# A change to a kernel

A Trainium2 kernel in raw Bass. Each change is traced through the code before it is run; then its result is given, and at the end why.

## The inputs

From the reference program:

~~~python
kernel_name = 'mk_macaron_d1_jaxref_r8_b5c540'
~~~

The reference program's inputs, by name, type and shape:

~~~text
L0_attn_hidden_states: float32 [2, 1024, 128]
L0_attn_in_proj_w: float32 [128, 512]
L0_attn_conv_w: float32 [256, 4]
L0_attn_conv_b: float32 [256]
L0_attn_x_proj_w: float32 [256, 96]
L0_attn_dt_proj_w: float32 [64, 256]
L0_attn_dt_bias: float32 [256]
L0_attn_A_log: float32 [256, 16]
L0_attn_D_param: float32 [256]
L0_attn_out_proj_w: float32 [256, 128]
L0_ffn_Wg: float32 [128, 8]
L0_ffn_bg: float32 [8]
L0_ffn_W1: float32 [8, 128, 512]
L0_ffn_b1: float32 [8, 512]
L0_ffn_W2: float32 [8, 512, 128]
L0_ffn_b2: float32 [8, 128]
L0_ffn_gamma: float32 [128]
L0_ffn_beta: float32 [128]
~~~

## The kernel

This version passes the check below. Parts that the changes do not touch are left out, as marked.

~~~python
from contextlib import ExitStack
import concourse.bass as bass
from concourse import mybir
F32 = mybir.dt.float32
F32R = mybir.dt.float32r
ALU = mybir.AluOpType
ACT = mybir.ActivationFunctionType
AX = mybir.AxisListType.X
P = 128
UT = 512
TT = UT // P
# ... lines 12 to 45 stand in the diff
def macaron(nc, hidden, in_w, conv_w, conv_b, xp_w, dt_w, dt_b, a_log, d_par, out_w,
            Wg, bg, W1, b1, W2, b2, gamma, beta, cw_dram, bc_dram, out):
    NB, L, D = hidden.shape
    E, _, DFF = W1.shape
    M = DFF // P
    DI = in_w.shape[1] // 2
    H = DI // P
    NS = a_log.shape[1]
    KC = conv_w.shape[1]
    R = dt_w.shape[0]
    NU = len(UNITS)
# ... lines 57 to 59 left out
    ROWS = NB1 + 3 * H + E
# ... lines 61 to 63 left out
    UNIT_TILES = [n for _, _, n in UNITS]
    UNIT_AT = [sum(UNIT_TILES[:u]) for u in range(NU)]
    GOES_ON = [any(UNITS[i][0] == UNITS[u][0] for i in range(u)) for u in range(NU)]
    LEAVES = [any(UNITS[i][0] == UNITS[u][0] for i in range(u + 1, NU)) for u in range(NU)]
    BEFORE = [max((i for i in range(u) if UNITS[i][0] == UNITS[u][0]), default=None) for u in range(NU)]
    CLEARED = [not GOES_ON[u] and any(GOES_ON[:u]) for u in range(NU)]
    def halos(u):
        return sum(GOES_ON[i] + CLEARED[i] + LEAVES[i] for i in range(u))
    def carries(u, n):
        return NS * sum(LEAVES[:u]) + n
    def width(u):
        return P * UNIT_TILES[u]
# ... lines 76 to 79 left out
    def tiles(k):
        return sum(UNIT_TILES[u] for u in units_of(k))
# ... lines 82 to 87 left out
    AT = sorted(TICKS * k + t for k, ts in PAIR_TICKS.items() for t in ts)
    def pairs_before(tick):
        return sum(1 for x in AT if x < tick) + sum(n for k, n in GAP.items() if TICKS * k <= tick)
    def pairs_at(k, t):
        tick = TICKS * k + t
        return range(pairs_before(tick), pairs_before(tick) + AT.count(tick))
# ... lines 94 to 102 stand in the diff
    def w1_use(k, e, m):
        return USES * k + QUARTER * (e // 2) + e % 2 * M + m
    def w2_use(k, e):
        return USES * k + QUARTER * (e // 2) + 2 * M + e % 2
    with ExitStack() as ctx:
        def sb(name, shape, dt=F32):
            return ctx.enter_context(nc.sbuf_tensor(name, shape, dt))
        def sem(name):
            return ctx.enter_context(nc.semaphore(name))
        def flat(ap):
            return ap.rearrange("p a b -> p (a b)")
        w1_hi = sb("w1_hi", [P, E, DFF], F32R)
        w1_lo = sb("w1_lo", [P, E, DFF], F32R)
# ... lines 116 to 123 stand in the diff
        gamma_h = sb("gamma_h", [P, D])
# ... lines 125 to 131 stand in the diff
        tri = sb("tri", [P, E, E])
        b1_col = cols[:, 0:NB1]
        convb_col = cols[:, NB1:NB1 + H]
        dtb_col = cols[:, NB1 + H:NB1 + 2 * H]
        dpar_col = cols[:, NB1 + 2 * H:NB1 + 3 * H]
        b2_col = cols[:, NB1 + 3 * H:ROWS]
# ... lines 138 to 142 left out
        on = sb("on", [P, TT, D])
# ... lines 144 to 148 left out
        f_mv = sb("f_mv", [P, TT, 2])
        f_rs = sb("f_rs", [P, TT])
        f_nm = sb("f_nm", [P, TT])
        o_st = sb("o_st", [P, TT, 6])
        o_mv = sb("o_mv", [P, TT, 2])
        o_rs = sb("o_rs", [P, TT])
        o_nm = sb("o_nm", [P, TT])
        m_st = sb("m_st", [P, TT, 6])
        m_mv = sb("m_mv", [P, TT, 2])
        m_rs = sb("m_rs", [P, TT])
        m_nm = sb("m_nm", [P, TT])
# ... lines 160 to 165 left out
        diff = flat(on[:, :, :])[:, 0:TT * E * E].rearrange("p (a m) -> p a m", a=TT)
        ties = flat(on[:, :, :])[:, TT * E * E:2 * TT * E * E].rearrange("p (a m) -> p a m", a=TT)
# ... lines 168 to 183 stand in the diff
        y_acc = sb("y_acc", [P, H, UT])
        decay = sb("decay", [P, DEC, UT])
        bc = sb("bc", [P, BCR, 2, UT])
        seen = sb("seen", [P, 2, UT])
        state = sb("state", [P, 2, UT])
# ... lines 189 to 197 stand in the diff
        dtu = [ctx.enter_context(nc.psum_tensor(f"dtu{i}", [P, UT], F32)) for i in range(H)]
        drive = ctx.enter_context(nc.psum_tensor("drive", [P, UT], F32))
# ... lines 200 to 202 left out
        ld_vec = sem("ld_vec")
        ld_mamba = sem("ld_mamba")
# ... lines 205 to 210 stand in the diff
        scaled = sem("scaled")
        f_stat = sem("f_stat")
        f_moment = sem("f_moment")
        rstd_f = sem("rstd_f")
# ... lines 215 to 231 left out
        o_moment = sem("o_moment")
        rstd_o = sem("rstd_o")
        applied_o = sem("applied_o")
        affine = sem("affine")
        ffn_added = sem("ffn_added")
        stored = sem("stored")
        m_stat = sem("m_stat")
        m_moment = sem("m_moment")
        rstd_m = sem("rstd_m")
        applied_m = sem("applied_m")
        xm_turned = sem("xm_turned")
# ... lines 243 to 263 stand in the diff
        driven = sem("driven")
        scanned = sem("scanned")
# ... lines 266 to 270 left out
        carried_p = sem("carried_p")
        y_gated = sem("y_gated")
# ... lines 273 to 279 stand in the diff
            return xs[:, UNIT_AT[u]:UNIT_AT[u] + UNIT_TILES[u], :]
        block = ctx.enter_context(nc.Block())
        @block.sync
        def _(sp):
            def unit_rows(t, u):
                b, at, n = UNITS[u]
                return t[b, P * at:P * at + P * n].rearrange("(r p) d -> p r d", p=P)
            sp.dma_start(x_unit(0), unit_rows(hidden, 0)).then_inc(ld_x[0], 16)
            sp.dma_start(rows[0:NB1, :], b1.rearrange("e (m p) -> (e m) p", p=P)).then_inc(ld_vec, 16)
# ... lines 289 to 291 left out
            sp.dma_start(rows[NB1 + 3 * H:ROWS, :], b2).then_inc(ld_vec, 16)
            sp.dma_start(bg_sb[:, :], bg.rearrange("(a e) -> a e", a=1).to_broadcast([P, E])).then_inc(ld_vec, 16)
            sp.dma_start(wg_in, Wg).then_inc(ld_vec, 16)
            for e in range(E):
                sp.dma_start(w1_in[e], W1[e]).then_inc(ld_w1[e], 16)
# ... lines 297 to 302 stand in the diff
            sp.dma_start(dtw_sb[:, :], dt_w).then_inc(ld_mamba, 16)
            sp.dma_start(wout_sb[:, :, :], out_w.rearrange("(h p) n -> p h n", p=P)).then_inc(ld_mamba, 16)
            def store_gates(k):
                sp.wait_ge(cwT_made, k + 1)
                sp.dma_start(cw_dram[k % 2, :, 0:tokens(k)], cwT[:, 0:tokens(k)]).then_inc(cw_stored, 16)
                sp.wait_ge(cw_stored, 16 * k + 16)
            def spread(k, j):
                wait(sp, gate_done, E * k + 2 * (j - 2) + 2)
                n = tokens(k)
                src = cw_dram[k % 2, 2 * j:2 * j + 2, 0:n].rearrange("(a e) c -> a e c", a=1).to_broadcast([P, 2, n])
                sp.dma_start(cwB[:, j % 2, :, 0:n], src).then_inc(cw_spread[j % 2], 16)
            def store_bc(u):
                sp.wait_ge(xdbl_read, 2 * u + 2)
                sp.dma_start(bc_dram[u, :, 0:width(u)], bc_rows[:, 0:width(u)]).then_inc(bc_stored, 16)
# ... lines 317 to 322 stand in the diff
                sp.dma_start(bc[:, q % BCR, :, 0:width(u)], src).then_inc(bc_loaded[q % BCR], 16)
            def load_ahead(qs):
# ... lines 325 to 327 left out
            def store(k):
                sp.wait_ge(ffn_added, k + 1)
                for u in units_of(k):
                    sp.dma_start(unit_rows(out, u), x_unit(u)).then_inc(stored, 16)
# ... lines 332 to 344 left out
                    for u, _ in front_steps(k, t, ("low",)):
# ... lines 346 to 353 left out
            sp.wait_ge(stored, 16 * NU)
        @block.gpsimd
        def _(pool):
            g = nc.gpsimd
            g.memset(ident[:, :], 0.0).then_inc(pool_setup, 1)
            pool.wait_ge(pool_setup, 1)
# ... lines 360 to 369 stand in the diff
                g.tensor_scalar(nm[:, :], flat(mv[:, :, 0:1]), -1.0, None, ALU.mult).then_inc(done, 1)
                pool.wait_ge(done, 4 * k + 2)
                g.tensor_tensor(rs[:, :], rs[:, :], mhalf[:, :], ALU.pow).then_inc(done, 1)
                pool.wait_ge(done, 4 * k + 3)
                g.tensor_tensor(nm[:, :], nm[:, :], rs[:, :], ALU.mult).then_inc(done, 1)
            def pair(q):
                u, n = q // NS, q % NS
# ... lines 377 to 382 stand in the diff
                wait(pool, added0, q)
                g.tensor_tensor(y_acc[:, 0, 0:w], first[:, 0, 0:w], seen[:, q % 2, 0:w], ALU.add).then_inc(added0, 1)
                pool.wait_ge(scanned, H * q + 2)
                wait(pool, added1, q)
                if LEAVES[u]:
                    g.tensor_copy(carry[:, UNITS[u][0], 1, n:n + 1], state[:, q % 2, w - 1:w]).then_inc(carried_p, 1)
                g.tensor_tensor(seen_p[:, 0:w], state[:, q % 2, 0:w], bc[:, q % BCR, 1, 0:w], ALU.mult).then_inc(seen_p_made, 1)
                pool.wait_ge(seen_p_made, q + 1)
# ... lines 391 to 397 stand in the diff
                g.tensor_tensor(zs[:, u % 2, 1, 0:w], zs[:, u % 2, 1, 0:w], y_acc[:, 1, 0:w], ALU.mult).then_inc(y_gated, 1)
            def pairs(qs):
                for q in qs:
                    pair(q)
                    if q % NS == NS - 1:
                        m_gate(q // NS)
            def add_expert(k, e):
# ... lines 405 to 409 left out
                else:
                    pool.wait_ge(acc_added, ADDS * k + e - 1)
                    g.tensor_tensor(acc[:, 0:w], acc[:, 0:w], gated[:, e % 2, 0:w], ALU.add).then_inc(acc_added, 1)
            def out_affine(k):
# ... lines 414 to 416 left out
                gb = gamma_h[:, :].rearrange("p (a d) -> p a d", a=1).to_broadcast([P, tiles(k), D])
                bb = beta_h[:, :].rearrange("p (a d) -> p a d", a=1).to_broadcast([P, tiles(k), D])
                o = on[:, 0:tiles(k), :]
# ... lines 420 to 425 stand in the diff
                        add_expert(k - 1, E - 1)
                    rstd(k, f_mv, f_rs, f_nm, f_moment, rstd_f)
                    pairs(pairs_gap(k))
                for t in range(TICKS):
                    if t == 0 and k >= 1 and k not in GAP:
                        add_expert(k - 1, E - 1)
                    if t == (3 if k in GAP else 2) and k >= 1:
                        rstd(k - 1, o_mv, o_rs, o_nm, o_moment, rstd_o)
                    if t == 4 and k >= 1:
                        out_affine(k - 1)
                    if k == K:
                        continue
                    if t % 4 == 0 and t > 0:
                        add_expert(k, t // 2 - 1)
                    if t % 4 == 3 and t > 3:
                        add_expert(k, t // 2 - 1)
                    for u, _ in front_steps(k, t, ("stats",)):
                        rstd(u, m_mv, m_rs, m_nm, m_moment, rstd_m)
                    for i, _ in pre_steps(k, t, ("norm",)):
                        rstd(i, f_mv, f_rs, f_nm, f_moment, rstd_f)
                    pairs(pairs_at(k, t))
        @block.vector
        def _(dve):
            v = nc.vector
            def split(hi, lo, src, count):
                v.tensor_copy(hi, src).then_inc(split_made, 1)
                dve.wait_ge(split_made, 2 * count + 1)
                v.tensor_tensor(lo, src, hi.bitcast(F32), ALU.subtract).then_inc(split_made, 1)
            def ln_stats(src, count, st, mv, stat, moment, done):
                for j in range(count):
                    last = v.bn_stats(st[:, j, :], src(j))
                last.then_inc(stat, 1)
                dve.wait_ge(stat, done + 1)
                for j in range(count):
                    last = v.bn_aggr(mv[:, j, :], st[:, j, :])
# ... lines 461 to 476 left out
            def route_top(k):
# ... lines 478 to 480 left out
                v.tensor_tensor(lg[:, 0:a, :], f_bank[:, 0:a * E].rearrange("p (a e) -> p a e", e=E), bgw,
                                ALU.add).then_inc(route, 1)
# ... lines 483 to 485 left out
                v.tensor_tensor(sh[:, 0:a, :], lg[:, 0:a, :], wide(top, a), ALU.subtract).then_inc(route, 1)
            def route_rest(k):
                a = tiles(k)
                mine = lg[:, 0:a, :].rearrange("p a (e b) -> p a e b", b=1).to_broadcast([P, a, E, E])
# ... lines 490 to 495 stand in the diff
                v.scalar_tensor_tensor(ti, d, 0.0, tr, ALU.is_equal, ALU.mult).then_inc(route, 1)
                dve.wait_ge(route, ROUTE * k + 5)
                v.scalar_tensor_tensor(d, d, 0.0, ti, ALU.is_gt, ALU.add).then_inc(route, 1)
                dve.wait_ge(route, ROUTE * k + 6)
                v.tensor_reduce(over[:, 0:a, :], d4, AX, ALU.add).then_inc(route, 1)
                dve.wait_ge(exps, k + 1)
                dve.wait_ge(route, ROUTE * k + 7)
                v.scalar_tensor_tensor(flat(num[:, 0:a, :]), flat(over[:, 0:a, :]), 2.0, flat(ex[:, 0:a, :]),
                                       ALU.is_lt, ALU.mult).then_inc(route, 1)
# ... lines 505 to 514 left out
                v.tensor_tensor(cw[:, 0:a, :], num[:, 0:a, :], wide(den, a), ALU.mult).then_inc(route, 1)
            def gate(k, e):
# ... lines 517 to 519 left out
                wait(dve, acc_added, ADDS * k + (max(1, e - 2) if e >= 2 else 0))
                v.scalar_tensor_tensor(gated[:, e % 2, 0:w], work[w2_use(k, e) % WB][:, 0:w], b2_col[:, e:e + 1],
                                       cwB[:, e // 2 % 2, e % 2, 0:w], ALU.add, ALU.mult).then_inc(gate_done, 1)
# ... lines 523 to 585 stand in the diff
            def pair(q):
                u, n = q // NS, q % NS
                w, b = width(u), UNITS[u][0]
# ... lines 589 to 640 left out
            v.tensor_copy(cols[:, :], m_bank[:, 0:ROWS]).then_inc(cols_made, 1)
            for e in range(E):
# ... lines 643 to 646 left out
                if e == 4:
                    route_rest(0)
# ... lines 649 to 658 stand in the diff
            for k in range(K + 1):
                if k in GAP and k >= 1:
                    gate(k - 1, E - 1)
                    if pairs_before(TICKS * k) == NQ:
# ... lines 663 to 669 left out
                for t in range(TICKS):
                    if t == 0 and k >= 1 and k not in GAP:
# ... lines 672 to 686 stand in the diff
                            pre_norm(i)
                        if step == "split":
# ... lines 689 to 695 left out
        def _(act):
            s = nc.scalar
# ... lines 698 to 704 stand in the diff
                w = tokens(k)
                use = w1_use(k, e, m)
                act.wait_ge(work_full, use + 1)
                if m == 0:
                    prior = w2_use(k, e - 2) if e >= 2 else w2_use(k - 1, e + E - 2)
                    wait(act, work_full, prior + 1)
                s.activation(hid[:, e % 2 * M + m, 0:w], work[use % WB][:, 0:w], ACT.Gelu,
                             bias=b1_col[:, e * M + m:e * M + m + 1]).then_inc(gelu_done, 1)
            def ln_apply(src, count, dst, rs, nm, done):
                for j in range(count):
                    last = s.activation(dst[:, j, :], src(j), ACT.Identity, scale=rs[:, j:j + 1], bias=nm[:, j:j + 1])
# ... lines 716 to 731 left out
            def cw_copy(k):
# ... lines 733 to 735 left out
                s.activation(cwT[:, 0:w], f_bank[0:E, 0:w], ACT.Copy).then_inc(cwT_made, 1)
            def out_apply(k):
                act.wait_ge(rstd_o, 4 * k + 4)
                if k >= 1:
                    act.wait_ge(ffn_added, k)
                if k + 1 < K:
                    act.wait_ge(route, ROUTE * (k + 1) + 7)
                ln_apply(lambda j: f_bank[:, j * D:(j + 1) * D], tiles(k), on, o_rs, o_nm, applied_o)
# ... lines 744 to 776 stand in the diff
                    wait(act, bc_stored, 16 * u)
                    ln_apply(lambda j: xs[:, UNIT_AT[u] + j, :], UNIT_TILES[u], xm, m_rs, m_nm, applied_m)
# ... lines 779 to 785 stand in the diff
                    x_half(u, 1)
                if step == "z0":
# ... lines 788 to 796 stand in the diff
                    s.activation(bc_rows[:, 0:w], m_bank[R:R + 2 * NS, 0:w], ACT.Copy).then_inc(xdbl_read, 1)
                if step == "dtr0":
# ... lines 799 to 826 stand in the diff
                    s.activation(decay[:, i % DEC, 0:w], dt[:, u % 2, h, 0:w], ACT.Exp,
                                 scale=a_neg[:, h, n:n + 1]).then_inc(decay_made, 1)
            def du(u):
                w = width(u)
                act.wait_ge(dtu_made, u + 1)
                for h in range(H):
                    last = s.activation(u_sb[:, h, 0:w], u_sb[:, h, 0:w], ACT.Copy, scale=dpar_col[:, h:h + 1])
                last.then_inc(du_made, 1)
            made, ready = [0], [0]
# ... lines 836 to 847 left out
            for k in range(K + 1):
# ... lines 849 to 854 left out
                for t in range(TICKS):
# ... lines 856 to 866 left out
                    until = TICKS * k + t // 4 * 4 + 8
                    ahead = pairs_before(until) - (GAP.get(k + 1, 0) if until == TICKS * k + TICKS else 0)
                    if t % 4 >= 2:
                        decays_to(ahead)
                    for m in range(M):
                        if t % 4 < 2:
# ... lines 873 to 884 stand in the diff
                            if step == "x_hi" and m == 1:
# ... lines 886 to 894 left out
        def _(pe):
            t_ = nc.tensor
            def three(dst, hi_w, lo_w, hi_x, lo_x):
                t_.matmul(dst, hi_w, hi_x, start=True, stop=False)
                t_.matmul(dst, hi_w, lo_x, start=False, stop=False)
                return t_.matmul(dst, lo_w, hi_x, start=False, stop=True)
# ... lines 901 to 921 left out
            def w2_(k, e, m):
# ... lines 923 to 929 left out
                last = t_.matmul(work[use % WB][:, 0:w], w2[:, e, m, :], hid[:, e % 2 * M + m, 0:w],
# ... lines 931 to 933 left out
            def turn_x(k):
# ... lines 935 to 938 left out
                for j in range(tiles(k)):
                    last = t_.transpose(f_bank[:, j * P:(j + 1) * P], xn[:, j, :], ident[:, :])
                last.then_inc(x_turned, 1)
            def logits(k):
                pe.wait_ge(x_lo_made, k + 1)
                for j in range(tiles(k)):
# ... lines 945 to 948 left out
                    last = t_.matmul(dst, xl, wg_hi[:, :], start=False, stop=True)
                last.then_inc(logits_made, 1)
            def turn_cw(k):
                pe.wait_ge(route, ROUTE * k + ROUTE)
                for j in range(tiles(k)):
                    last = t_.transpose(f_bank[0:E, j * P:(j + 1) * P], cw[:, j, :], ident[:, :])
                last.then_inc(cw_turned, 1)
            def turn_out(k):
# ... lines 957 to 959 left out
                for j in range(tiles(k)):
                    last = t_.transpose(f_bank[:, j * D:(j + 1) * D], acc[:, j * P:(j + 1) * P], ident[:, :])
                last.then_inc(out_turned, 1)
            def in_proj(u, i):
# ... lines 964 to 975 stand in the diff
                    pe.wait_ge(xdbl_read, 2 * u + 2)
                else:
                    pe.wait_ge(dt_read, 2 * u + 1)
                t_.matmul(m_bank[:, 0:w], dtw_sb[:, h * P:(h + 1) * P], dt_low[:, 0:w],
                          start=True, stop=True).then_inc(dt_made, 1)
            def front(u, step):
                w = width(u)
                if step == "turn":
                    pe.wait_ge(applied_m, u + 1)
                    if u >= 1:
                        pe.wait_ge(dt_read, 2 * u)
                    wait(pe, mamba_added, projected[0])
                    for j in range(UNIT_TILES[u]):
                        last = t_.transpose(m_bank[:, j * P:(j + 1) * P], xm[:, j, :], ident[:, :])
                    last.then_inc(xm_turned, 1)
                if step == "in0":
                    in_proj(u, 0)
                if step == "in1":
                    in_proj(u, 1)
                if step == "in2":
                    in_proj(u, 2)
# ... lines 997 to 1004 stand in the diff
                    last.then_inc(xdbl_made, 1)
                if step == "dt0":
                    dt_proj(u, 0)
                if step == "dt1":
                    dt_proj(u, 1)
            fronts, projected = [0], [0]
            def out_proj(u):
                pe.wait_ge(y_gated, 2 * u + 2)
                pe.wait_ge(dt_read, 2 * fronts[0])
                for j in range(UNIT_TILES[u]):
                    for h in range(H):
                        last = t_.matmul(m_bank[:, j * D:(j + 1) * D], zs[:, u % 2, h, j * P:(j + 1) * P], wout_sb[:, h, :],
# ... lines 1017 to 1028 left out
            for k in range(K + 1):
# ... lines 1030 to 1035 left out
                for t in range(TICKS):
                    for m in range(M):
# ... lines 1038 to 1042 left out
                        if k in GAP and (t, m) == ((0, 2) if k >= 1 else (1, 1)):
                            turn_cw(k)
                        if k >= 1 and (t, m) == ((2, 1) if k in GAP else (1, 2)):
# ... lines 1046 to 1056 stand in the diff
                                    turn_x(i)
                                if step == "logits":
# ... lines 1059 to 1084 left out
~~~

## The check

Each version is built for the chip and then run in the instruction-level simulator with its race detector on. The run must end, and the outputs must be finite and agree with the reference within bounds. A version can fail by a data race, a semaphore race, a deadlock, NaN or inf, wrong values, a read of memory that it has not written, or a refusal by the build. The simulator fills memory that was never written with NaN and refuses most reads of bytes that still belong to an earlier tile. The race detector takes semaphore waits and drains, with what follows from them, as order. Queue order serves between TensorE's matmuls and transposes, except in the row-tile case below; on another engine it does not order a compute instruction's write after an earlier compute instruction's read, whatever the distance. It also counts as data races, when nothing orders them, two engines on one PSUM bank and 32-partition quadrant, reads included; two matmuls from different row tiles of one tiling mode into one bank and quadrant; and two Pool instructions in which different Q7 cores both read or both write the same 16 partitions, the cores being counted from each operand's start partition. A wait on an engine's compute instruction covers its earlier compute instructions. Most reads of SBUF or PSUM bytes last written under another tensor's name are refused, padding included.

## Change 1, to the kernel above

~~~diff
--- before.py
+++ after.py
@@ -12,34 +12,27 @@
 EPS_LN = 1e-5
 EPS_GATE = 1e-8
 WB = 3
-DEC = 12
+DEC = 16
 BCR = 4
-HALF_LN2 = 0.34657359027997264
-LEAD = 0.28174657258139
-LN_QUARTER_LEAD = -2.653041652007189
-A1, A0 = 1.267423698171514, 1.1272198435930603
-B1, B0 = -0.7712079220645582, 2.0020421682902847
-UNITS = ((0, 0, 4), (1, 0, 4), (0, 4, 4), (1, 4, 4))
-SLOTS = ((1, (0,)), (1, (1,)), (1, (2,)), (1, (3,)), (2, (0,)), (2, (1,)), (2, (2,)), (2, (3,)))
+UNITS = ((0, 0, 2), (0, 2, 2), (1, 0, 4), (0, 4, 4), (1, 4, 4))
+SLOTS = ((1, (0,)), (1, (1,)), (1, (2,)), (1, (3,)), (1, (4,)), (2, (0, 1)), (2, (2,)), (2, (3,)), (2, (4,)))
 TICKS = 16
-PAIR_TICKS = {1: (14, 15),
-              2: (2, 3, 4, 6, 7, 8, 10, 11, 12, 14, 15, 16),
-              3: (2, 3, 4, 5, 6, 7, 8, 10, 11, 12, 14, 15, 16),
-              4: (2, 3, 4, 5, 6, 7, 8, 10, 11, 12, 14, 15),
-              5: (2, 3, 4, 6, 7, 8, 10, 11, 12, 14, 15),
-              6: (2, 3, 4, 6, 7, 8, 10, 11, 12, 14)}
-GAP = {0: 0, 5: 2, 6: 2, 7: 0}
+ELEVEN = (1, 2, 4, 5, 6, 8, 9, 10, 12, 13, 14)
+PAIR_TICKS = {1: (10, 11, 13, 14, 15),
+              2: tuple(range(16)),
+              3: tuple(range(13)) + (14, 15),
+              4: ELEVEN, 5: ELEVEN, 6: ELEVEN,
+              7: (1, 2, 4, 5, 6, 8, 9, 10, 12)}
+GAP = {0: 0, 7: 2, 8: 0}
 PRE = ("norm", "apply", "turn", "x_hi", "split", "logits", "top", "exp", "rest", "turn_cw", "cw_copy", "spread")
-EARLY = (5, 6, 7, 7, 8, 9, 10, 11, 12, 13, 13, 14)
-PRE_AT = {1: EARLY, 2: EARLY, 3: EARLY, 4: (8, 9, 10, 10, 11, 12, 13, 14, 15, 16, 16, 16)}
-FRONT = ("stats", "apply", "turn", "xm_hi", "xm_lo", "in0", "x0", "in1", "x1", "conv0", "conv1", "in2", "z0", "in3", "z1",
-         "u_tanh", "z_silu", "x_silu", "x_proj", "low", "dt0", "dtr0", "dt1", "dtr1", "sp_exp", "sp1", "sp_sq", "sp2")
-FIRST = (4, 6, 7, 7, 7, 7, 7, 7, 7, 8, 8, 8, 8, 9, 9, 9, 9, 9, 10, 10, 11, 11, 11, 11, 11, 12, 12, 12)
-LATER = (0, 1, 2, 2, 3, 4, 4, 4, 4, 5, 6, 5, 5, 6, 6, 7, 7, 8, 8, 8, 9, 9, 9, 9, 9, 10, 10, 11)
-FRONT_AT = {0: (1, FIRST), 1: (2, tuple(5 + t for t in LATER)), 2: (3, tuple(6 + t for t in LATER)),
-            3: (4, tuple(10 + t for t in LATER))}
-TILE = {"turn": 0, "in0": 1, "in1": 3, "in2": 2, "in3": 1, "x_proj": 3, "dt0": 0, "dt1": 2}
-READ = {"xm_hi": 0, "x0": 1, "x1": 3, "z0": 2, "z1": 1, "low": 3, "dtr0": 0, "dtr1": 2}
+EARLY = (6, 7, 8, 8, 9, 10, 11, 11, 12, 13, 13, 14)
+PRE_AT = {k: EARLY for k in range(1, 7)}
+FRONT = ("stats", "apply", "turn", "xm_hi", "xm_lo", "in0", "x0", "in1", "x1", "in2", "z0", "in3", "z1",
+         "x_proj", "low", "dt0", "dtr0", "dt1", "dtr1")
+SHORT = (16, 20, 22, 22, 20, 24, 24, 27, 27, 29, 29, 31, 31, 33, 33, 35, 35, 37, 37)
+LONG = (16, 23, 25, 25, 24, 27, 27, 29, 29, 31, 31, 32, 32, 34, 34, 36, 36, 38, 38)
+EASY = (28, 33, 37, 37, 40, 41, 41, 44, 44, 46, 46, 47, 47, 52, 52, 56, 56, 58, 58)
+FRONT_AT = {0: (1, SHORT), 1: (2, SHORT), 2: (3, LONG), 3: (4, EASY), 4: (5, EASY)}
 def wait(eng, sem, value):
     if value > 0:
         eng.wait_ge(sem, value)
@@ -94,9 +87,9 @@
     def pairs_gap(k):
         n = pairs_before(TICKS * k)
         return range(n - GAP.get(k, 0), n)
-    def front_steps(k, t, names):
-        return [(u, name) for u, (slot, ticks) in FRONT_AT.items() for name, at in zip(FRONT, ticks)
-                if name in names and TICKS * slot + at == TICKS * k + t]
+    def front_steps(k, t, names, m=None):
+        return [(u, name) for u, (slot, steps) in FRONT_AT.items() for name, at in zip(FRONT, steps)
+                if name in names and TICKS * slot + at // 4 == TICKS * k + t and m in (None, at % 4)]
     def pre_steps(k, t, names):
         return [(i, name) for i, ticks in PRE_AT.items() for name, at in zip(PRE, ticks)
                 if name in names and TICKS * (i - 1) + at == TICKS * k + t]
@@ -116,8 +109,10 @@
         w2 = sb("w2", [P, E, M, D])
         wg_hi = sb("wg_hi", [P, E], F32R)
         wg_lo = sb("wg_lo", [P, E], F32R)
-        win_hi = sb("win_hi", [P, 2 * DI], F32R)
-        win_lo = sb("win_lo", [P, 2 * DI], F32R)
+        wx_hi = sb("wx_hi", [P, KC, DI], F32R)
+        wx_lo = sb("wx_lo", [P, KC, DI], F32R)
+        wz_hi = sb("wz_hi", [P, DI], F32R)
+        wz_lo = sb("wz_lo", [P, DI], F32R)
         xp_sb = sb("xp_sb", [P, H, R + 2 * NS])
         dtw_sb = sb("dtw_sb", [R, DI])
         wout_sb = sb("wout_sb", [P, H, D])
@@ -125,7 +120,6 @@
         beta_h = sb("beta_h", [P, D])
         bg_sb = sb("bg_sb", [P, E])
         cols = sb("cols", [P, ROWS])
-        convw_sb = sb("convw_sb", [P, H, KC])
         a_neg = sb("a_neg", [P, H, NS])
         ident = sb("ident", [P, P])
         mhalf = sb("mhalf", [P, TT])
@@ -168,16 +162,11 @@
         top = sb("top", [P, TT])
         whole = sb("whole", [P, TT])
         den = sb("den", [P, TT])
-        sp_bias = sb("sp_bias", [P, 4])
         xm = sb("xm", [P, TT, D])
-        xm_hi = sb("xm_hi", [P, UT], F32R)
-        xm_lo = sb("xm_lo", [P, UT], F32R)
-        xpad = sb("xpad", [P, H, KC - 1 + UT])
-        halo = sb("halo", [P, NB, H, KC - 1])
+        xm_s = sb("xm_s", [P, 2, KC - 1 + UT], F32R)
+        halo = sb("halo", [P, NB, 2, KC - 1], F32R)
         u_sb = sb("u", [P, H, UT])
         zs = sb("zs", [P, 2, H, UT])
-        tmp_a = sb("tmp_a", [P, H, UT])
-        tmp_b = sb("tmp_b", [P, H, UT])
         dt = sb("dt", [P, 2, H, UT])
         dt_low = flat(xm[:, :, :])[0:R]
         bc_rows = flat(xm[:, :, :])[R:R + 2 * NS]
@@ -189,9 +178,11 @@
         seen_p = sb("seen_p", [P, UT])
         carry = sb("carry", [P, NB, H, NS])
         w1_in = [decay[:, e, :] for e in range(E)]
-        win_in = flat(tmp_a[:, :, :])[:, 0:2 * DI]
-        wg_in = tmp_b[:, 0, 0:E]
-        rows = tmp_b[0:ROWS, 1, 0:P]
+        win_in = flat(state[:, :, :])[:, 0:2 * DI]
+        wx = flat(y_acc[:, :, :])[:, 0:KC * DI].rearrange("p (k c) -> p k c", k=KC)
+        convw_in = flat(bc[:, 0])[:, 0:KC * DI]
+        wg_in = seen[:, 0, 0:E]
+        rows = seen[0:ROWS, 1, 0:P]
         work = [ctx.enter_context(nc.psum_tensor(f"work{i}", [P, UT], F32)) for i in range(WB)]
         f_bank = ctx.enter_context(nc.psum_tensor("f_bank", [P, UT], F32))
         m_bank = ctx.enter_context(nc.psum_tensor("m_bank", [P, UT], F32))
@@ -205,6 +196,7 @@
         ident_made = sem("ident_made")
         pool_setup = sem("pool_setup")
         split_made = sem("split_made")
+        wx_made = sem("wx_made")
         cols_turned = sem("cols_turned")
         cols_made = sem("cols_made")
         a_made = sem("a_made")
@@ -243,21 +235,15 @@
         xm_hi_made = sem("xm_hi_made")
         xm_lo_made = sem("xm_lo_made")
         in_made = sem("in_made")
-        x_read = sem("x_read")
-        z_read = sem("z_read")
-        halo_set = sem("halo_set")
-        conv = sem("conv")
-        x_tanhed = sem("x_tanhed")
         x_silu = sem("x_silu")
         z_silu = sem("z_silu")
+        halo_set = sem("halo_set")
         xdbl_made = sem("xdbl_made")
         xdbl_read = sem("xdbl_read")
         bc_stored = sem("bc_stored")
         bc_loaded = [sem(f"bc_loaded_{i}") for i in range(BCR)]
         dt_made = sem("dt_made")
         dt_read = sem("dt_read")
-        sp_act = sem("sp_act")
-        sp_dve = sem("sp_dve")
         dtu_made = sem("dtu_made")
         du_made = sem("du_made")
         decay_made = sem("decay_made")
@@ -273,7 +259,6 @@
         mamba_made = sem("mamba_made")
         mamba_added = sem("mamba_added")
         ROUTE = 12
-        SPA, SPD = 5, 4
         def x_slot(k):
             return xs[:, tile0(k):tile0(k) + tiles(k), :]
         def x_unit(u):
@@ -297,6 +282,7 @@
             for e in range(E):
                 sp.dma_start(w2[:, e], W2[e].rearrange("(m p) d -> p m d", p=P)).then_inc(ld_w2, 16)
             sp.dma_start(win_in, in_w).then_inc(ld_mamba, 16)
+            sp.dma_start(convw_in, conv_w.rearrange("(a c) k -> a (c k)", a=1).to_broadcast([P, DI * KC])).then_inc(ld_mamba, 16)
             for u in range(1, NU):
                 sp.dma_start(x_unit(u), unit_rows(hidden, u)).then_inc(ld_x[u], 16)
             sp.dma_start(xp_sb[:, :, :], xp_w.rearrange("(h p) n -> p h n", p=P)).then_inc(ld_mamba, 16)
@@ -317,6 +303,8 @@
             def load_bc(q):
                 u, n = q // NS, q % NS
                 sp.wait_ge(bc_stored, 16 * u + 16)
+                if q == 0:
+                    sp.wait_ge(wx_made, 1)
                 wait(sp, seen_made, q - BCR + 1)
                 wait(sp, seen_p_made, q - BCR + 1)
                 src = bc_dram[u, :, 0:width(u)].rearrange("(j n) t -> n j t", n=NS)[n:n + 1].to_broadcast([P, 2, width(u)])
@@ -360,10 +348,7 @@
             g.affine_select(out=ident[:, :], in_=ident[:, :], compare_op=ALU.not_equal, fill=1.0, base=0,
                             pattern=[[-1, P]], channel_multiplier=1).then_inc(ident_made, 1)
             g.memset(mhalf[:, :], -0.5)
-            for i, value in enumerate((HALF_LN2, A1, B1, LN_QUARTER_LEAD)):
-                g.memset(sp_bias[:, i:i + 1], value)
-            g.memset(xpad[:, :, 0:KC - 1], 0.0).then_inc(pool_setup, 1)
-            pool.wait_ge(pool_setup, 2)
+            g.memset(xm_s[:, :, 0:KC - 1].bitcast(F32), 0.0).then_inc(pool_setup, 1)
             def rstd(k, mv, rs, nm, needed, done):
                 pool.wait_ge(needed, k + 1)
                 g.tensor_scalar(rs[:, :], flat(mv[:, :, 1:2]), EPS_LN, None, ALU.add).then_inc(done, 1)
@@ -377,6 +362,8 @@
                 w = width(u)
                 if n == 0:
                     pool.wait_ge(du_made, u + 1)
+                    if u == 0:
+                        pool.wait_ge(split_made, 2 * (E + 3))
                     wait(pool, y_gated, 2 * u)
                 first = u_sb if n == 0 else y_acc
                 pool.wait_ge(seen_made, q + 1)
@@ -391,7 +378,7 @@
                 g.tensor_tensor(y_acc[:, 1, 0:w], first[:, 1, 0:w], seen_p[:, 0:w], ALU.add).then_inc(added1, 1)
             def m_gate(u):
                 w = width(u)
-                pool.wait_ge(z_silu, u + 1)
+                pool.wait_ge(z_silu, 2 * u + 2)
                 pool.wait_ge(added0, NS * u + NS)
                 g.tensor_tensor(zs[:, u % 2, 0, 0:w], zs[:, u % 2, 0, 0:w], y_acc[:, 0, 0:w], ALU.mult).then_inc(y_gated, 1)
                 pool.wait_ge(added1, NS * u + NS)
@@ -420,6 +407,8 @@
                 g.tensor_tensor(o, o, gb, ALU.mult).then_inc(affine, 1)
                 pool.wait_ge(affine, 2 * k + 1)
                 g.tensor_tensor(o, o, bb, ALU.add).then_inc(affine, 1)
+                pool.wait_ge(affine, 2 * k + 2)
+                g.tensor_tensor(x_slot(k), x_slot(k), o, ALU.add).then_inc(ffn_added, 1)
             for k in range(K + 1):
                 if k in GAP:
                     if k >= 1:
@@ -490,6 +479,7 @@
                 other = lg[:, 0:a, :].rearrange("p a (b e) -> p a b e", b=1).to_broadcast([P, a, E, E])
                 d, ti = diff[:, 0:a, :], ties[:, 0:a, :]
                 d4 = d.rearrange("p a (e j) -> p a e j", e=E)
+                wait(dve, ffn_added, k - 1)
                 tr = tri[:, :, :].rearrange("p (a e) j -> p a (e j)", a=1).to_broadcast([P, a, E * E])
                 v.tensor_tensor(d4, other, mine, ALU.subtract).then_inc(route, 1)
                 dve.wait_ge(route, ROUTE * k + 4)
@@ -523,63 +513,27 @@
             def out_norm(k):
                 dve.wait_ge(out_turned, k + 1)
                 ln_stats(lambda j: f_bank[:, j * D:(j + 1) * D], tiles(k), o_st, o_mv, o_stat, o_moment, k)
-            def out_add(k):
-                dve.wait_ge(affine, 2 * k + 2)
-                v.tensor_tensor(x_slot(k), x_slot(k), on[:, 0:tiles(k), :], ALU.add).then_inc(ffn_added, 1)
-            def conv_half(u, h):
-                w = width(u)
-                if h == 0 and GOES_ON[u]:
-                    dve.wait_ge(sp_dve, SPD * u)
-                    v.tensor_copy(xpad[:, :, 0:KC - 1], halo[:, UNITS[u][0]]).then_inc(halo_set, 1)
-                if h == 0 and CLEARED[u]:
-                    dve.wait_ge(sp_dve, SPD * u)
-                    v.memset(xpad[:, :, 0:KC - 1], 0.0).then_inc(halo_set, 1)
-                dve.wait_ge(x_read, 2 * u + h + 1)
-                wait(dve, halo_set, halos(u) + (GOES_ON[u] or CLEARED[u]))
-                for i in range(KC - 1):
-                    wait(dve, conv, (KC - 1) * (H * u + h) + i)
-                    v.scalar_tensor_tensor(u_sb[:, h, 0:w], xpad[:, h, i:i + w], convw_sb[:, h, i:i + 1], u_sb[:, h, 0:w],
-                                           ALU.mult, ALU.add).then_inc(conv, 1)
-                if h == H - 1 and LEAVES[u]:
-                    v.tensor_copy(halo[:, UNITS[u][0]], xpad[:, :, w:w + KC - 1]).then_inc(halo_set, 1)
             def front(u, step):
-                w = width(u)
+                w, b = width(u), UNITS[u][0]
                 if step == "stats":
                     dve.wait_ge(ffn_added, first_ffn(u) + 1)
                     ln_stats(lambda j: xs[:, UNIT_AT[u] + j, :], UNIT_TILES[u], m_st, m_mv, m_stat, m_moment, u)
                 if step == "xm_lo":
+                    hi, lo = xm_s[:, 0, KC - 1:KC - 1 + w], xm_s[:, 1, KC - 1:KC - 1 + w]
                     dve.wait_ge(xm_hi_made, u + 1)
-                    v.tensor_tensor(xm_lo[:, 0:w], m_bank[:, 0:w], xm_hi[:, 0:w].bitcast(F32),
-                                    ALU.subtract).then_inc(xm_lo_made, 1)
-                if step == "conv0":
-                    conv_half(u, 0)
-                if step == "conv1":
-                    conv_half(u, 1)
-                if step == "z_silu":
-                    dve.wait_ge(z_read, 2 * u + 2)
-                    z = zs[:, u % 2, :, 0:w]
-                    v.scalar_tensor_tensor(z, tmp_a[:, :, 0:w], 1.0, z, ALU.add, ALU.mult).then_inc(z_silu, 1)
-                if step == "x_silu":
-                    dve.wait_ge(x_tanhed, u + 1)
-                    a = u_sb[:, :, 0:w]
-                    v.scalar_tensor_tensor(a, tmp_b[:, :, 0:w], 1.0, a, ALU.add, ALU.mult).then_inc(x_silu, 1)
-                a, b = tmp_a[:, :, 0:w], tmp_b[:, :, 0:w]
-                if step == "sp1":
-                    dve.wait_ge(sp_act, SPA * u + 2)
-                    v.scalar_tensor_tensor(b, a, 1.0, b, ALU.add, ALU.mult).then_inc(sp_dve, 1)
-                if step == "sp2":
-                    dve.wait_ge(sp_act, SPA * u + 4)
-                    v.scalar_tensor_tensor(a, a, B0, b, ALU.add, ALU.mult).then_inc(sp_dve, 1)
-                    dve.wait_ge(sp_act, SPA * u + 5)
-                    dve.wait_ge(sp_dve, SPD * u + 2)
-                    v.scalar_tensor_tensor(a, xpad[:, :, KC - 1:KC - 1 + w], A0, a, ALU.add, ALU.mult).then_inc(sp_dve, 1)
-                    dve.wait_ge(sp_dve, SPD * u + 3)
-                    dve.wait_ge(dt_read, 2 * u + 2)
-                    d = dt[:, u % 2, :, 0:w]
-                    v.tensor_tensor(d, d, a, ALU.add).then_inc(sp_dve, 1)
+                    if GOES_ON[u]:
+                        v.tensor_copy(xm_s[:, :, 0:KC - 1], halo[:, b]).then_inc(halo_set, 1)
+                    if CLEARED[u]:
+                        v.memset(xm_s[:, :, 0:KC - 1].bitcast(F32), 0.0).then_inc(halo_set, 1)
+                    v.tensor_tensor(lo, m_bank[:, 0:w], hi.bitcast(F32), ALU.subtract).then_inc(xm_lo_made, 1)
+                    if LEAVES[u]:
+                        dve.wait_ge(xm_lo_made, u + 1)
+                        wait(dve, halo_set, halos(u) + GOES_ON[u])
+                        v.tensor_copy(halo[:, b], xm_s[:, :, w:w + KC - 1]).then_inc(halo_set, 1)
             def make_dtu(u):
                 w = width(u)
-                dve.wait_ge(sp_dve, SPD * u + SPD)
+                dve.wait_ge(dt_read, 2 * u + 2)
+                dve.wait_ge(x_silu, 2 * u + 2)
                 for h in range(H):
                     last = v.tensor_tensor(dtu[h][:, 0:w], dt[:, u % 2, h, 0:w], u_sb[:, h, 0:w], ALU.mult)
                 last.then_inc(dtu_made, 1)
@@ -649,10 +603,12 @@
                 dve.wait_ge(ld_w1[e], 16)
                 split(w1_hi[:, e], w1_lo[:, e], w1_in[e], e + 1)
             dve.wait_ge(ld_mamba, 16 * 8)
-            split(win_hi[:, :], win_lo[:, :], win_in, E + 1)
+            split(wz_hi[:, :], wz_lo[:, :], win_in[:, DI:2 * DI], E + 1)
+            v.tensor_tensor(wx, win_in[:, 0:DI].rearrange("p (a c) -> p a c", a=1).to_broadcast([P, KC, DI]),
+                            convw_in.rearrange("p (c k) -> p k c", k=KC), ALU.mult).then_inc(wx_made, 1)
+            dve.wait_ge(wx_made, 1)
+            split(wx_hi[:, :, :], wx_lo[:, :, :], wx, E + 2)
             dve.wait_ge(cols_made, 1)
-            v.tensor_scalar(convb_col, convb_col, 0.5, None, ALU.mult)
-            v.tensor_scalar(flat(convw_sb[:, :, :]), flat(convw_sb[:, :, :]), 0.5, None, ALU.mult)
             v.tensor_scalar(gamma_h[:, :], gamma_h[:, :], 0.5, None, ALU.mult).then_inc(scaled, 1)
             v.tensor_scalar(beta_h[:, :], beta_h[:, :], 0.5, None, ALU.mult).then_inc(scaled, 1)
             dve.wait_ge(scaled, 2)
@@ -672,15 +628,13 @@
                         gate(k - 1, E - 1)
                     if t == (3 if k in GAP else 2) and k >= 1:
                         out_norm(k - 1)
-                    if t == (4 if k == 1 else 5) and k >= 1:
-                        out_add(k - 1)
                     if k == K:
                         continue
                     if t % 4 == 0 and t > 0:
                         gate(k, t // 2 - 1)
                     if t % 4 == 3:
                         gate(k, t // 2 - 1)
-                    for u, step in front_steps(k, t, ("stats", "xm_lo", "conv0", "conv1", "z_silu", "x_silu", "sp1", "sp2")):
+                    for u, step in front_steps(k, t, ("stats", "xm_lo")):
                         front(u, step)
                     for i, step in pre_steps(k, t, ("norm", "split", "top", "rest")):
                         if step == "norm":
@@ -698,7 +652,6 @@
             act.dma_start(gamma_h[:, :], gamma.rearrange("(a e) -> a e", a=1).to_broadcast([P, D])).then_inc(ld_mamba, 16)
             act.dma_start(beta_h[:, :], beta.rearrange("(a e) -> a e", a=1).to_broadcast([P, D])).then_inc(ld_mamba, 16)
             act.dma_start(a_neg[:, :, :], a_log.rearrange("(h p) n -> p h n", p=P)).then_inc(ld_mamba, 16)
-            act.dma_start(convw_sb[:, :, :], conv_w.rearrange("(h p) n -> p h n", p=P)).then_inc(ld_mamba, 16)
             act.wait_ge(cols_made, 1)
             act.wait_ge(pool_setup, 2)
             def gelu(k, e, m):
@@ -744,33 +697,24 @@
             def x_half(u, h):
                 w = width(u)
                 act.wait_ge(in_made, 2 * H * u + h + 1)
-                wait(act, sp_dve, SPD * u)
                 if u >= 1:
-                    wait(act, halo_set, halos(u))
                     act.wait_ge(added0, NS * (u - 1) + 1)
                     act.wait_ge(added1, NS * (u - 1) + 1)
-                s.activation(xpad[:, h, KC - 1:KC - 1 + w], m_bank[:, 0:w], ACT.Copy)
-                s.activation(u_sb[:, h, 0:w], m_bank[:, 0:w], ACT.Identity, scale=convw_sb[:, h, KC - 1:KC],
-                             bias=convb_col[:, h:h + 1]).then_inc(x_read, 1)
+                s.activation(u_sb[:, h, 0:w], m_bank[:, 0:w], ACT.Silu, bias=convb_col[:, h:h + 1]).then_inc(x_silu, 1)
             def z_half(u, h):
                 w = width(u)
                 act.wait_ge(in_made, 2 * H * u + H + h + 1)
                 if u >= 2:
                     act.wait_ge(mamba_made, u - 1)
-                wait(act, sp_dve, SPD * u)
-                s.activation(zs[:, u % 2, h, 0:w], m_bank[:, 0:w], ACT.Copy, scale=0.5)
-                s.activation(tmp_a[:, h, 0:w], m_bank[:, 0:w], ACT.Tanh, scale=0.5).then_inc(z_read, 1)
+                s.activation(zs[:, u % 2, h, 0:w], m_bank[:, 0:w], ACT.Silu).then_inc(z_silu, 1)
             def dt_half(u, h):
                 w = width(u)
                 act.wait_ge(dt_made, 2 * u + h + 1)
-                act.wait_ge(z_silu, u + 1)
                 if u >= 2:
                     act.wait_ge(scanned, H * NS * (u - 1))
-                s.activation(tmp_a[:, h, 0:w], m_bank[:, 0:w], ACT.Abs, bias=dtb_col[:, h:h + 1])
-                s.activation(dt[:, u % 2, h, 0:w], m_bank[:, 0:w], ACT.Relu, bias=dtb_col[:, h:h + 1]).then_inc(dt_read, 1)
+                s.activation(dt[:, u % 2, h, 0:w], m_bank[:, 0:w], ACT.Softplus, bias=dtb_col[:, h:h + 1]).then_inc(dt_read, 1)
             def front(u, step):
                 w = width(u)
-                a, b = tmp_a[:, :, 0:w], tmp_b[:, :, 0:w]
                 if step == "apply":
                     act.wait_ge(rstd_m, 4 * u + 4)
                     wait(act, dt_made, 2 * u)
@@ -779,7 +723,8 @@
                 if step == "xm_hi":
                     act.wait_ge(xm_turned, u + 1)
                     wait(act, in_made, 2 * H * u)
-                    s.activation(xm_hi[:, 0:w], m_bank[:, 0:w], ACT.Copy).then_inc(xm_hi_made, 1)
+                    wait(act, halo_set, halos(u))
+                    s.activation(xm_s[:, 0, KC - 1:KC - 1 + w], m_bank[:, 0:w], ACT.Copy).then_inc(xm_hi_made, 1)
                 if step == "x0":
                     x_half(u, 0)
                 if step == "x1":
@@ -788,9 +733,6 @@
                     z_half(u, 0)
                 if step == "z1":
                     z_half(u, 1)
-                if step == "u_tanh":
-                    act.wait_ge(conv, (KC - 1) * (H * u + H))
-                    s.activation(b, u_sb[:, :, 0:w], ACT.Tanh).then_inc(x_tanhed, 1)
                 if step == "low":
                     act.wait_ge(xdbl_made, u + 1)
                     s.activation(dt_low[:, 0:w], m_bank[0:R, 0:w], ACT.Copy).then_inc(xdbl_read, 1)
@@ -799,28 +741,14 @@
                     dt_half(u, 0)
                 if step == "dtr1":
                     dt_half(u, 1)
-                if step == "sp_exp":
-                    act.wait_ge(dt_read, 2 * u + 2)
-                    act.wait_ge(x_silu, u + 1)
-                    s.activation(b, a, ACT.Exp, scale=-1.0, bias=sp_bias[:, 3:4]).then_inc(sp_act, 1)
-                    act.wait_ge(sp_act, SPA * u + 1)
-                    s.activation(a, a, ACT.Tanh, scale=0.5, bias=sp_bias[:, 0:1]).then_inc(sp_act, 1)
-                if step == "sp_sq":
-                    act.wait_ge(sp_dve, SPD * u + 1)
-                    q = xpad[:, :, KC - 1:KC - 1 + w]
-                    s.activation(q, b, ACT.Square, scale=1.0 / LEAD).then_inc(sp_act, 1)
-                    act.wait_ge(sp_act, SPA * u + 3)
-                    s.activation(a, q, ACT.Square, bias=sp_bias[:, 2:3]).then_inc(sp_act, 1)
-                    act.wait_ge(sp_act, SPA * u + 4)
-                    s.activation(q, q, ACT.Square, bias=sp_bias[:, 1:2]).then_inc(sp_act, 1)
             def decays(q):
                 u, n = q // NS, q % NS
                 w = width(u)
                 if q == 0:
                     act.wait_ge(a_made, 2)
-                    act.wait_ge(split_made, 2 * (E + 2))
+                    act.wait_ge(split_made, 2 * (E + 1))
                 if n == 0:
-                    act.wait_ge(sp_dve, SPD * u + SPD)
+                    act.wait_ge(dt_read, 2 * u + 2)
                 for h in range(H):
                     i = H * q + h
                     wait(act, scanned, i - DEC + 1)
@@ -873,12 +801,10 @@
                             gelu(k, t // 4 * 2 + t % 4, m)
                         if k in GAP and (t, m) == ((0, 2) if k >= 1 else (1, 1)):
                             cw_copy(k)
-                        for u, step in front_steps(k, t, ("apply", "xm_hi", "x0", "x1", "z0", "z1", "u_tanh", "low",
-                                                          "dtr0", "dtr1", "sp_exp", "sp_sq")):
-                            if m == READ.get(step, 3):
-                                front(u, step)
-                                if step == "sp_sq":
-                                    ready[0] = NS * (u + 1)
+                        for u, step in front_steps(k, t, ("apply", "xm_hi", "x0", "x1", "z0", "z1", "low", "dtr0", "dtr1"), m):
+                            front(u, step)
+                            if step == "dtr1":
+                                ready[0] = NS * (u + 1)
                         for i, step in pre_steps(k, t, ("apply", "x_hi", "exp", "cw_copy")):
                             if step == "apply" and m == 3:
                                 pre_apply(i)
@@ -964,12 +890,22 @@
                 w = width(u)
                 if i == 0:
                     pe.wait_ge(xm_lo_made, u + 1)
+                    wait(pe, halo_set, halos(u) + (GOES_ON[u] or CLEARED[u]))
+                    if u == 0:
+                        pe.wait_ge(split_made, 2 * (E + 3))
                 elif i <= H:
-                    pe.wait_ge(x_read, 2 * u + i)
+                    pe.wait_ge(x_silu, 2 * u + i)
                 else:
-                    pe.wait_ge(z_read, 2 * u + i - H)
-                cut = slice(i * P, (i + 1) * P)
-                three(m_bank[:, 0:w], win_hi[:, cut], win_lo[:, cut], xm_hi[:, 0:w], xm_lo[:, 0:w]).then_inc(in_made, 1)
+                    pe.wait_ge(z_silu, 2 * u + i - H)
+                cut = slice(i % H * P, i % H * P + P)
+                taps = range(KC) if i < H else (KC - 1,)
+                for tap in taps:
+                    hi_w, lo_w = (wx_hi[:, tap, cut], wx_lo[:, tap, cut]) if i < H else (wz_hi[:, cut], wz_lo[:, cut])
+                    hi_x, lo_x = xm_s[:, 0, tap:tap + w], xm_s[:, 1, tap:tap + w]
+                    t_.matmul(m_bank[:, 0:w], hi_w, hi_x, start=tap == taps[0], stop=False)
+                    t_.matmul(m_bank[:, 0:w], hi_w, lo_x, start=False, stop=False)
+                    last = t_.matmul(m_bank[:, 0:w], lo_w, hi_x, start=False, stop=tap == KC - 1)
+                last.then_inc(in_made, 1)
             def dt_proj(u, h):
                 w = width(u)
                 if h == 0:
@@ -997,8 +933,8 @@
                 if step == "in3":
                     in_proj(u, 3)
                 if step == "x_proj":
-                    pe.wait_ge(x_silu, u + 1)
-                    pe.wait_ge(z_read, 2 * u + 2)
+                    pe.wait_ge(x_silu, 2 * u + 2)
+                    pe.wait_ge(z_silu, 2 * u + 2)
                     for h in range(H):
                         last = t_.matmul(m_bank[0:R + 2 * NS, 0:w], xp_sb[:, h, :], u_sb[:, h, 0:w],
                                          start=h == 0, stop=h == H - 1)
@@ -1046,11 +982,10 @@
                             turn_out(k - 1)
                         if k == K:
                             continue
-                        for u, step in front_steps(k, t, TILE):
-                            if m == TILE[step]:
-                                front(u, step)
-                                if step == "dt1":
-                                    fronts[0] = u + 1
+                        for u, step in front_steps(k, t, ("turn", "in0", "in1", "in2", "in3", "x_proj", "dt0", "dt1"), m):
+                            front(u, step)
+                            if step == "dt1":
+                                fronts[0] = u + 1
                         if m == 1:
                             for i, step in pre_steps(k, t, ("turn", "logits", "turn_cw")):
                                 if step == "turn":
~~~

### Trace

1. The hunks in order.
 - Constants: DEC 12 to 16, five units, new tick tables, steps in quarter ticks, softplus constants gone.
 - `front_steps` gains `m`.
 - SBUF: `win_hi/lo`, `convw_sb`, `sp_bias`, `xm_hi/lo`, `xpad`, `tmp_a/b` go; `wx_hi/lo`, `wz_hi/lo`, `xm_s` come; `halo` becomes F32R.
 - Staging: `win_in` in `state`, `wx` in `y_acc`, `convw_in` in `bc[:,0]`, `wg_in` and `rows` in `seen`.
 - Semaphores: `wx_made` is new; `x_read`, `z_read`, `conv`, `x_tanhed`, `sp_*` go.
 - SP: conv_w broadcast load; `load_bc(0)` waits `wx_made`.
 - Pool: memset of the `xm_s` pad; pair 0 waits for splits; `m_gate` counts; the residual add moves from DVE to Pool.
 - DVE: `route_rest` waits `ffn_added`; convolution removed; `xm_lo` moves halos; the weights are folded.
 - ACT: Silu and Softplus; PE: four taps by three matmuls.

2. Space. Per partition, bytes added: DEC 4*512*4 = 8192; `wx_hi/lo` 2*4*256*4 = 8192 (taking DI = 256, since H = 2 is fixed by the four in_proj steps); `wz` 2048; `xm_s` 2*515*4 = 4120. Removed: `win` 2*512*4 = 4096; `xm_hi/lo` 4096; `xpad` 4120; `tmp_a/b` 8192; small ones. Net: 22552 against about 20550 removed. Growth in these tensors is near 2 KB. The total cannot be formed, because allocations are left out; growth is small.

3. Staging. Who still owns `state`, `y_acc`, `bc[:,0]`, `seen` at load time? `win_in` is 512 floats of `state`'s 1024. The first state write is scan 1, which follows decay 1; `decays(0)` waits `split_made >= 2*(E+1)`. Counts: splits before are wg (count 0) and E for w1 (1..E), so `wz` is index E+1 and ends at 2*(E+2). The old wait was 2*(E+2), after win, with w1_in in `decay`. Now 2*(E+1) covers w1's last split, index E, which ends at 2E+2. That closes `decay`. For `state`, scans run on DVE after the wx product, which DVE itself waits for with `wx_made`; that closes it by semaphore. `convw_in` is read by that product too, and `load_bc(0)` waits `wx_made`. Only slot 0 of `bc` is involved, and q = 0 is the first load of slot 0.

4. `y_acc`. Pair 0 on Pool waits `split_made >= 2*(E+3)`. The wx split is index E+2, ending at 2*(E+3). Its lo read of `wx` is complete then. In `split`, the wait is 2*count+1, giving 2E+5 for index E+2, satisfied after its own hi. Correct. `seen[:,0]` as `wg_in` and `seen[:,1]` as `rows`: the reader of `rows` is the PE transpose that leads to `cols_made`, and DVE writes `cols`. DVE's first `seen` write comes after `cols_made`. `wg_in` is read by split 0, whose lo is followed by later split waits. Both close.

5. `ld_mamba` count. Old: win, xp, dtw, wout on SP, gamma, beta, a_neg, convw on ACT: eight. New: win, convw, xp, dtw, wout, gamma, beta, a_neg: eight. `16 * 8` still agrees.

6. `pool_setup`. First memset gives 1, the `xm_s` memset gives 2, and ACT waits 2. Pool's own `pool.wait_ge(pool_setup, 2)` is dropped; `mhalf` is read by `pow` on Pool. Do different cores touch the same partitions? Both start at partition 0, so each core reads what it wrote. Does the detector order Pool write and Pool read? Chain: ACT waits `pool_setup` 2, which covers the earlier `mhalf` memset; rstd begins with a wait on `needed`, which is DVE's `f_moment`, `o_moment` or `m_moment`. The first `f_moment` depends on DVE statistics of x from DMA, not on ACT. Within rstd, the waits are on `done` 4k+1 and later, before `pow` at 4k+2; `done` 1 is posted by Pool's tensor_scalar, after the memsets in the queue. By the check's rule a wait on an engine's compute instruction covers its earlier compute instructions, so `mhalf` is covered. The same rule closes `ident`.

7. The pad of `xm_s`: who orders Pool's zeros before PE reads? PE in0 waits `xm_lo_made`, and DVE's `xm_lo` waits `xm_hi_made` from ACT, which waited `pool_setup` 2 at its start. Closed. The float32r tile is written through a float32 bitcast of zeros, which needs no rounding; the passing code reads hi by `bitcast(F32)`. Does the builder demand a float32r producer for fp32r matmul operands? The Trainium skill does not say, and a memset is not shown to be refused.

8. Halo counts. UNITS: u0 (0,0,2), u1 (0,2,2), u2 (1,0,4), u3 (0,4,4), u4 (1,4,4). GOES_ON = F,T,F,T,T. LEAVES = T,T,T,F,F. CLEARED[2] = T. halos: 0,1,3,5,6,7. u0: leave copy takes 1. u1: `xm_hi` waits 1, copy-in gives 2, then wait halos(1)+1 = 2, leave gives 3. u2: memset gives 4; GOES_ON false, so the leave wait is halos(2)+0 = 3, but the copy reads `xm_s[:, :, w:w+3]` with w = 512, columns 512..514, disjoint from the pad 0..2. PE waits 3+1 = 4. u3: wait 5, copy-in gives 6, PE waits 6. u4: 7 follows. Sound.

9. Overwrites of `xm_s`. ACT's `xm_hi` for u waits `in_made` 4u, all of u-1's projections, and `halo_set` halos(u) for the DVE copy. DVE pad writes come after `xm_hi_made`, so follow. DVE reading `halo` at u1 came from its own u0 copy; ordered through ACT's `halo_set` wait and `xm_hi_made`. ACT writes column 3 on, and `xm_lo` reads hi there after the wait. Leave copy of `lo` waits `xm_lo_made`. F32R copies stay F32R.

10. PE stop flag: `stop=tap == KC - 1`, start at `taps[0]`; the z case uses tap 3 for both. The causal shift: out[t] = sum over tap of x[t+tap-3]*w[tap], matching the old slices `i:i+w`, with the last tap at KC-1. `wx` index p,k,c = win*conv[c,k], from `convw_in` laid out (c k). Correct. Odd offsets of 4-byte elements are aligned.

11. m_bank order for u. `turn` waits `dt_read` 2u; in0 `xm_lo_made` covers ACT's hi read as well; in1 waits `x_silu` 2u+1; in2 2u+2; in3 `z_silu` 2u+1; x_proj waits both. `out_proj` waits `dt_read` 2*`fronts[0]`, so it must not fall between `turn` and `dt1`. SHORT turns at 22, slot 1: tick 21 m2, dt1 at 37 gives tick 25 m1. u1: slot 2, tick 37 m2 to 41 m1. u2: slot 3, LONG turn 25: tick 54 m1 to 57. u3: slot 4, 73 to 78. u4: slot 5, 89 to 94.
 Could an out_proj fall in between? Its placement is in left-out lines.

12. SHORT order: xm_hi and xm_lo are 22 and 20, i.e. both tick 5; xm_lo on DVE is placed by tick only. EASY xm_lo 40 is tick 10 after xm_hi 37 (9). in0 at 24 is tick 6, x0 the same quarter. No later producer appears before its consumer on one queue: SHORT z0 29 with in2 29, ACT after PE across engines. `x_proj` 33, low 33, dt0 35.

13. Pair count: NQ = 5*NS. PAIR_TICKS totals: 5+16+15+33+9 = 78, plus GAP 2 = 80, so NS = 16. Old: 2+12+13+12+11+10 = 60 plus 4 = 64 = 4*16. Agrees. Availability: first pairs at tick 26; u0's dtr1 at tick 25. Pair 16: slot 1 has 5, slot 2 eleven more at ticks 32..42; pair 16 at tick 43, dtr1 of u1 at 41. Pair 32: slot 2 ends at 21, slot 3 eleven more 48..58; pair 32 at tick 59, u2 done 57. Pair 48: slot 3 ends at 36, slot 4 has 11 = 47, pair 48 at slot 5's second, tick 82; u3 done at 78. Pair 64: slot 5 ends 58, slot 6 69; pair 64 at slot 6's sixth, tick 104; u4 done at 94.
 The decays look ahead is capped through `ready`.

14. `dtu` overwrite: make_dtu waits `dt_read` and `x_silu`; the earlier pair order on DVE and Pool is partly left out. `u_sb` rewritten by x_half(u) waits added0/1 of n = 0 in u-1, as Pool reads `u_sb` there; PE's and DVE's reads precede via du. x0 of u1 at tick 38 needs added of pair 0 at 26. x0 of u2 at 54 needs pair 16 at 43. u3 at 74 needs pair 32 at 59. u4 at 90 needs pair 48 at 82. Fine.

15. The moved residual: Pool writes `x_slot(k)` and posts `ffn_added` k+1 after affine 2k+2. DVE's `route_rest(k)` writes `diff` and `ties` in `on`, waiting `ffn_added` k-1, so Pool's reads of batch k-2 are covered. Batch k-1's out comes after `route` (k)+7 in out_apply. Cycle? Pre of batch i in `PRE_AT` runs in slot i-1: rest is at tick 13 of slot i-1, where batch i-2's add is at tick 4. No cycle. `x_slot` readers: ln on ACT `front apply` follows stats' wait on `ffn_added`; the mamba add on DVE into xs is earlier for that slot or follows in left-out lines. Stats of u0: slot 1 tick 4 (16//4) needs ffn_added 1, Pool's out_affine(0) at tick 4 of slot 1 comes before front_steps there. Stats for EASY is tick 7. u1's slot 2, tick 4 the same.

16. Activation functions: Silu and Softplus are used with Gelu. Silu is a listed function; the page's enumeration of functions ends in an ellipsis, so Softplus is not settled there. Each set switch costs about 2.7 µs by the Trainium skill's ScalarE page; that is time, not correctness. Dropping the hand-made tanh softplus suggests no value loss: x via Silu with no 0.5 scaling, and `convb_col` halving removed to match. z_silu full, old form (tanh+1)*z/2 the same.

17. Forecast: every reused buffer traced has a wait that closes it. The riskiest new access is the wx staging in `y_acc`, closed by `pool.wait_ge(split_made, 2 * (E + 3))`. Remaining doubt rests on Softplus being accepted by build and simulator, and on left-out out_proj placement. The expected result is a pass.

Verdict before the run: it passes the check (chance of passing: 66 in 100).

### Result

The version read memory that it had not written, or went out of bounds.

~~~text
RuntimeError: Attempt to read data for sbuf tensor f_mv (id: 37) accessed memory that's partially uninitialized
~~~

## Trying a fix

The message names `f_mv`, shape [P, TT, 2] with TT = 4, and calls the data read partially uninitialized; id 37 is the tensor's number. `SLOTS` now begins with `(1, (0,))`, and unit 0 of `UNITS` is `(0, 0, 2)`, so `tiles(0)` is 2. `ln_stats` runs `v.bn_aggr(mv[:, j, :], ...)` for j = 0 and 1 only. On Pool, `rstd(0, f_mv, ...)` then reads `flat(mv[:, :, 1:2])`, four tiles, of which tiles 2 and 3 were never written. The new `UNITS` line set this off: every old unit had four tiles. The reads and writes of `rstd` have to stop at the tiles of the batch or unit. `o_mv` (`tiles(0)`) and `m_mv` (`UNIT_TILES[0]`) have the same slip. All calls pass through `rstd`, so narrowing there, `mhalf` included, mends the three; clearing the tensors would only hide stale tiles.

~~~diff
--- before.py
+++ after.py
@@ -351,9 +351,11 @@
             g.memset(xm_s[:, :, 0:KC - 1].bitcast(F32), 0.0).then_inc(pool_setup, 1)
             def rstd(k, mv, rs, nm, needed, done):
+                a = UNIT_TILES[k] if mv is m_mv else tiles(k)
+                mv, rs, nm = mv[:, 0:a, :], rs[:, 0:a], nm[:, 0:a]
                 pool.wait_ge(needed, k + 1)
                 g.tensor_scalar(rs[:, :], flat(mv[:, :, 1:2]), EPS_LN, None, ALU.add).then_inc(done, 1)
                 g.tensor_scalar(nm[:, :], flat(mv[:, :, 0:1]), -1.0, None, ALU.mult).then_inc(done, 1)
                 pool.wait_ge(done, 4 * k + 2)
-                g.tensor_tensor(rs[:, :], rs[:, :], mhalf[:, :], ALU.pow).then_inc(done, 1)
+                g.tensor_tensor(rs[:, :], rs[:, :], mhalf[:, 0:a], ALU.pow).then_inc(done, 1)
                 pool.wait_ge(done, 4 * k + 3)
                 g.tensor_tensor(nm[:, :], nm[:, :], rs[:, :], ALU.mult).then_inc(done, 1)
~~~

Each `rstd` now touches exactly the tiles that `bn_aggr` wrote and that `ln_apply` reads, so the unwritten tiles drop out for `f_mv`, `o_mv` and `m_mv`. The four increments of `done` and all waits stay, no space is added, and accesses only shrink, so no new race arises. The failure came very early, so most of the change has not yet run: Softplus, the float32r pad, the new tick tables and left-out lines that may assume four tiles could still fail. Chance of passing: 66 in 100.

The patched version passed the check.

The run confirms that narrowing `rstd` to `a` tiles cures the fault and that nothing behind it fails the check; it was not run on a chip. It adds no order and gives up no overlap or part of the change. No run tested `o_mv` or `m_mv` alone. The try states `tiles(0)` as 2 though `units_of` is left out. Its forecast lists "the float32r pad" as not yet run, but that memset stands before `rstd` in Pool's queue.

## Why change 1 failed

The check decides the case: most reads of memory never written are refused, this one among them, whether or not the result is used. Before the change every unit had TT = 4 tiles, so `rstd`'s full-width operands met only written columns. A chip would not be harmed: the extra columns are worked per element, and `ln_apply` uses only `rs[:, j:j + 1]` and `nm[:, j:j + 1]` for `j` below the count.

The trace in hindsight. Steps 6 and 15 went past the place. Step 6 concluded "`mhalf` is covered" after following order inside `rstd`, and no step took the width of its operands. Step 8 listed "u0 (0,0,2), u1 (0,2,2)" and used the units only for halos. It was assumed that helpers fit a two-tile unit, though `rs[:, :]` and `for j in range(count)` were both printed.

Step 17's "every reused buffer traced has a wait" looked at waits, while this fault is one of extent.

Step 13 miscounts one place: after 58 pairs, pair 64 is the seventh of slot 6, at tick 96 + 9 = 105, not the sixth at 104. Its conclusion stands, since u4 is done at 94. Step 15 puts "rest" at tick 13 of slot i-1; it is the ninth name in `PRE`, and the ninth entry of `EARLY` is 12. Its conclusion stands too, since tick 12 is still after the add at tick 4. Step 6 says that the waits on `done` in `rstd` are on 4k+1 and later; the first one printed is `pool.wait_ge(done, 4 * k + 2)`. What it concludes about the order of `mhalf` stands, since that wait also comes before the `pow`.

To carry over. When a change makes some units smaller than the tile a helper was written for, compare the columns each full-width read takes with the columns its producer's loop writes, starting from the first call.
